# A change to a kernel

A Trainium2 kernel in raw Bass. Each change is traced through the code before it is run; then its result is given, and at the end why.

## The inputs

From the reference program:

~~~python
kernel_name = 'mk_macaron_d1_jaxref_r8_72c62c'
~~~

The reference program's inputs, by name, type and shape:

~~~text
L0_attn_x: float32 [4, 512, 256]
L0_attn_wq_codes: float32 [256, 2048]
L0_attn_wq_scales: float32 [8, 2048]
L0_attn_bq: float32 [2048]
L0_attn_wk_codes: float32 [256, 2048]
L0_attn_wk_scales: float32 [8, 2048]
L0_attn_bk: float32 [2048]
L0_attn_wv_codes: float32 [256, 2048]
L0_attn_wv_scales: float32 [8, 2048]
L0_attn_bv: float32 [2048]
L0_attn_wo_codes: float32 [2048, 256]
L0_attn_wo_scales: float32 [64, 256]
L0_attn_bo: float32 [256]
L0_ffn_router_w: float32 [16, 256]
L0_ffn_gate_w: float32 [16, 256, 128]
L0_ffn_up_w: float32 [16, 256, 128]
L0_ffn_down_w: float32 [16, 128, 256]
L0_ffn_shared_gate_w: float32 [256, 256]
L0_ffn_shared_up_w: float32 [256, 256]
L0_ffn_shared_down_w: float32 [256, 256]
~~~

## The kernel

This version passes the check below. Parts that the changes do not touch are left out, as marked.

~~~python
from contextlib import ExitStack
import concourse.bass as bass
from concourse import mybir
P = 128
F32 = mybir.dt.float32
F32R = mybir.dt.float32r
BF16 = mybir.dt.bfloat16
F16 = mybir.dt.float16
I32 = mybir.dt.int32
U32 = mybir.dt.uint32
ALU = mybir.AluOpType
ACT = mybir.ActivationFunctionType
# ... lines 13 to 16 left out
B, S, D = 4, 512, 256
NTOK = B * S
NT = NTOK // P
KT = D // P
H, HD = 16, 128
QB = S // P
NE, TOPK, FE, FS = 16, 2, 128, 256
HG = 4
NG = H // HG
UNITS = B * H
LN_EPS = 1e-5
ROOT_SEED = float(0x5F3759DF)
SM_SCALE = float(HD) ** -0.5
P_SCALE = 2.0 ** 15
RUNS = 3
SEG = RUNS * NE
REGION = NTOK + P
SPARE = NE * REGION
XROWS = SPARE + P
FILL = P * NE // P
NR = 48
NPAIR = NR // 2
W_SH = KT * 2 * FS + (FS // P) * D
W_EX = KT * 2 * FE + D
CH = W_EX
SH_CHUNKS = W_SH // CH
NCHUNK = SH_CHUNKS + NE
STAGES = 4
RESULTS = 3
EARLY = (1, 2)
FIRST_PRE = 3
SECOND_PRE = 9
PART = 2 * HD
PARTS_G = 4 * HG
C_ID, C_IOTA, C_S = 0, 128, 144
C_T = C_S + SEG + 1
C_FILL = C_T + 2
C_ROW = C_FILL + 2
WORDS = NR // 4
C_NEED = C_ROW + NPAIR + WORDS
C_N = C_NEED + NPAIR
GROUPS = (1, 3) + 5 * (4,)
FIRST_RUN = 4
assert ((QB - 1) * S * TOPK - NE * (P - 1)) / P > 2 * FIRST_RUN - 1
MOST = 20
assert ((QB - 1) * S * TOPK + NE * (P - 1)) // P <= 2 * MOST
BLANKS = -(-(NR - 2 * FIRST_RUN) * P // REGION)
COMBINE_AT = {21: (0, 1, 2), 22: (3, 4, 5), 23: (6, 7)}
SLOW_FROM = 9
O_XT = 0
O_SH = O_XT + 2 * KT * NTOK
O_Z = O_SH + 2 * W_SH
O_SMALL = O_Z + NE * 2 * W_EX
O_T1 = O_Z + 25600
R_WORDS = O_SMALL + 3072
Y_WORDS = NT * D
O_PM = Y_WORDS
O_RAW = O_PM + QB * S
WORK = O_RAW + 3 * CH
def wait(eng, sem, value):
    if value > 0:
        eng.wait_ge(sem, value)
class Carver:
    def __init__(self, tensor, start=0):
        self.t, self.at = tensor, start
    def cut(self, words):
        a = self.t[:, self.at:self.at + words]
        self.at += words
        return a
class Steps:
    def __init__(self, eng, sem):
        self.eng, self.sem, self.n = eng, sem, 0
    def did(self, ins):
        ins.then_inc(self.sem, 1)
        self.n += 1
    def settle(self):
        self.eng.wait_ge(self.sem, self.n)
    def link(self, ins):
        self.did(ins)
# ... lines 96 to 108 stand in the diff
    "wprep q k v s o y q_hi q_lo k_hi k_lo v_hi v_lo max exp sums rsum p_a p_b cast_pool o_hi o_lo y_add sh_out sh_in"
).split()
def build(nc, t):
    with ExitStack() as ctx:
        def sb(name, shape, dt=F32):
            return ctx.enter_context(nc.sbuf_tensor(name, shape, dt))
        m = Views()
        m.X = sb("X", [P, NT, D])
        with nc.sbuf_tensor("under_sh", [P, O_SH], F32), \
             nc.sbuf_tensor("turned0", [P, 2, 2, 2, QB, P], F16) as turned0, \
             nc.sbuf_tensor("under_1", [P, O_T1 - O_SH - QB * S], F32), \
             nc.sbuf_tensor("turned1", [P, 2, 2, 2, QB, P], F16) as turned1:
            m.turned = (turned0, turned1)
        R = sb("R", [P, R_WORDS], F32R)
        work = sb("work", [P, WORK])
        cst = sb("cst", [P, C_N])
        m.cst = cst
        m.ident = cst[:, C_ID:C_ID + P]
        m.iota = cst[:, C_IOTA:C_IOTA + NE]
        m.tri = sb("tri", [P, P], BF16)
        m.one = sb("one", [P, P], BF16)
        m.stats = sb("stats", [P, QB, 6])
        m.mv = sb("mv", [P, NT, 2])
        m.ln = sb("ln", [P, 2, 4, QB])
        m.rstd = sb("rstd", [P, 2, NT])
        m.rw = sb("rw", [P, KT, 2, NE], F32R)
        m.A = sb("A", [P, NT + 1, NE], BF16)
        m.hot = sb("hot", [P, 2, TOPK, QB, NE])
        m.lg = sb("lg", [P, QB, NE])
        m.top = sb("top", [P, QB, 8])
        m.idx = sb("idx", [P, QB, 8], U32)
        m.dl = sb("dl", [P, 3, NT])
        m.wt = sb("wt", [P, TOPK, NT])
        m.pos = sb("pos", [P, TOPK, NT], I32)
        tab = sb("tab", [P, 2 * SEG + 2 + NE + QB])
        runs = sb("runs", [P, QB * NE + 4 * SEG])
        m.tt = sb("tt", [P, 4])
        m.gpos = sb("gpos", [P, TOPK, NT], I32)
        m.fill = sb("fill", [P, 1], I32)
        m.toff = sb("toff", [1, NPAIR], I32)
        m.words = sb("words", [1, WORDS], I32)
        m.need = sb("need", [1, B * RESULTS], I32)
        m.bias = sb("bias", [P, 3, H])
        soft = sb("soft", [P, 3, QB])
        m.mx, m.sm, m.ri = (soft[:, i, :] for i in range(3))
        m.bank = [ctx.enter_context(nc.psum_tensor(f"bank{i}", [P, 512], F32)) for i in range(8)]
# ... lines 155 to 160 left out
        m.any_rows = [R[:, at:at + NT * D].bitcast(F32) for at in (O_XT, O_Z)]
# ... lines 162 to 169 left out
        c = Carver(R, O_Z)
        m.Wv = c.cut(2 * 2 * KT * HG * HD).rearrange("p (g l k n) -> p g l k n", g=2, l=2, k=KT)
        m.V = c.cut(2 * 2 * QB * HG * HD).rearrange("p (i l b n) -> p i l b n", i=2, l=2, b=QB)
        m.Wh = c.cut(HG * 3 * 2 * PART).rearrange("p (h a l n) -> p h a l n", h=HG, a=3, l=2)
        m.qT = c.cut(2 * S).rearrange("p (l n) -> p l n", l=2)
        m.kT = c.cut(2 * S).rearrange("p (l n) -> p l n", l=2)
        m.PT = c.cut(2 * QB * S).rearrange("p (l b n) -> p l b n", l=2, b=QB)
        m.oT = c.cut(2 * S).rearrange("p (l n) -> p l n", l=2)
        assert c.at == O_T1 and O_T1 + QB * S <= R_WORDS and QB * S <= 2 * W_SH
        Yw = work[:, 0:Y_WORDS]
        m.rows = Yw.rearrange("p (t d) -> p t d", t=NT)
        m.sg_later = m.rows[:, NT - 4:NT, :].rearrange("p (j i) d -> p j i d", j=2)
        m.yb = Yw[:, 0:TOPK * QB * D].rearrange("p (b k t d) -> p b k t d", b=1, k=TOPK, t=QB)
        m.xna = Yw[:, TOPK * QB * D:2 * TOPK * QB * D].rearrange("p (b t d) -> p b t d", b=2, t=QB)
        m.pre_raw = Yw[:, 0:2 * W_EX].rearrange("p (b n) -> p b n", b=2)
        m.pre_w = Yw[:, 2 * W_EX:4 * W_EX].rearrange("p (l n) -> p l n", l=2)
        m.bo = Yw[:, 4 * W_EX:4 * W_EX + D]
        Pw = work[:, O_PM:O_RAW]
        m.planes = Pw.bitcast(F16).rearrange("p (q l n) -> p q l n", q=QB, l=2)
        m.tri_one = Pw[:, 0:2 * P]
        m.rwT = Pw[:, 2 * P:2 * P + KT * NE].rearrange("p (k e) -> p k e", k=KT)
        c = Carver(runs)
        m.count = c.cut(QB * NE).rearrange("p (q e) -> p q e", q=QB)
        m.upto = c.cut(SEG).bitcast(I32).rearrange("p (r e) -> p r e", r=RUNS)
        m.length, m.cum, m.ahead = c.cut(SEG), c.cut(SEG), c.cut(SEG)
        c = Carver(tab)
        m.begin, m.shift, m.own, m.skipped = c.cut(SEG + 1), c.cut(SEG), c.cut(NE), c.cut(QB)
        assert CH <= 4 * D
        m.sg_first = Pw[:, 4 * D:4 * D + 2 * S].rearrange("p (j n) -> p j n", j=2)
        c = Carver(Pw)
        m.dnb = c.cut(RESULTS * 2 * D).rearrange("p (b n) -> p b n", b=RESULTS)
        m.hr = c.cut(4 * P).rearrange("p (b j n) -> p b j n", b=2, j=2)
        Rw = work[:, O_RAW:WORK]
        m.stg = [Rw[:, i * CH:(i + 1) * CH] for i in range(3)] + [Pw[:, 0:CH]]
        c = Carver(Rw, 3 * CH - 3 * QB * NE)
        m.lg_sb = c.cut(2 * QB * NE)
        m.rk_sb = c.cut(QB * NE)
        m.hT2 = m.xT[:, :, :, 0:S].rearrange("p l j n -> p j l n")
        m.raw = Rw[:, 0:2 * 4 * PART].rearrange("p (c b n) -> p c b n", c=2, b=4)
        s = {}
        def sem(name):
            s[name] = ctx.enter_context(nc.semaphore(name if len(name) > 2 else f"a_{name}"))
            return s[name]
# ... lines 213 to 218 stand in the diff
        m.y_first = [sem(f"y_first{i}") for i in range(B)]
        m.y_in = [sem(f"y_in{i}") for i in range(B)]
        m.raw_in = [sem(f"raw_in{i}") for i in range(4)]
        m.flipped = [sem(f"flip{h}") for h in range(2)]
        block = ctx.enter_context(nc.Block())
        @block.sync
        def _(sp):
            sync_program(nc, sp, t, m, s)
        @block.gpsimd
        def _(pool):
            pool_program(nc, pool, m, s)
        @block.scalar
        def _(act):
            act_program(nc, act, t, m, s)
        @block.vector
        def _(dve):
            dve_program(nc, dve, m, s)
        @block.tensor
        def _(pe):
            pe_program(nc, pe, m, s)
XS_F = 32 * (NR // NT)
PUT_F = 16 * (NPAIR // RESULTS)
STORE_AT = 11
PART_AT = {13: 0, 15: 1, 17: 2, 19: 3}
COUNT = (2 * QB * NE, 2 * QB * NE + NT * NE)
TABLE = (COUNT[1], COUNT[1] + NPAIR + WORDS)
def chunk_place(m, c):
    if c < SH_CHUNKS:
        return [m.Wsh[:, l, c * CH:(c + 1) * CH] for l in range(2)]
    return [m.We[:, c - SH_CHUNKS, l, :] for l in range(2)]
def shared_banks(f, step):
    if (f, step) == (1, 3):
        return 0, 4
    return (6, 0) if f == 0 and step < EARLY[0] else (0, 6)
def gate_bank(m, f, k):
    late = f == 1 and k >= 2 * EARLY[1]
    return m.bank[(2 if late else 4) + k % 2]
def shared_place(m, f, k):
    if k < 2 * EARLY[f]:
        return m.sg_first[:, k % 2].rearrange("p (i d) -> p i d", i=2)
    return m.sg_later[:, k % 2]
def turned_h(m, f, step):
    return m.hT2 if (f, step) in ((1, 1), (1, 2)) else m.hT
# ... lines 262 to 292 left out
def weight_work():
    work = {1: [("o", 0, 0)], 2: [("o", 0, 1)], 3: [("o", 0, 2)], 4: [("o", 0, 3)]}
    for g in range(1, NG):
        first = 16 * g
        for hh in range(HG):
            at = 4 + hh // 2 if g == 1 else first - 8 + hh // 2
            work.setdefault(at, []).append(("v", g, hh))
        for hh in range(HG):
            work.setdefault(first - HG + hh, []).extend([("q", g, hh), ("k", g, hh)])
        for hh in range(HG):
            work.setdefault(first + max(0, hh - 1), []).append(("o", g, hh))
# ... lines 304 to 312 left out
    return g * PARTS_G + {"v": hh, "q": HG + 2 * hh, "k": HG + 2 * hh + 1, "o": 3 * HG + hh}[kind]
def whole_block(m, u, l, kb):
    return m.turned[u % 2][:, :, :, l, kb, :]
def whole_into(m, l, kb):
    return m.PT[:, l, kb, :].rearrange("p (h q n) -> p h q n", h=2, q=2)
def sync_program(nc, sp, t, m, s):
    def x_load(q):
        sp.dma_start(m.X[:, QB * q:QB * q + QB, :], t["x"][q * S:(q + 1) * S, :]
                     .rearrange("(p t) d -> p t d", p=P)).then_inc(m.x_in[q], 16)
    def chunk(c):
        wait(sp, s["w_lo"], c - STAGES + 1)
        sp.dma_start(m.stg[c % STAGES], t["ffn_w"][:, c * CH:(c + 1) * CH]).then_inc(m.staged[c % STAGES], 16)
    x_load(0)
    x_load(1)
    sp.dma_start(m.cst[:], t["consts"]).then_inc(s["cst_in"], 16)
    sp.dma_start(m.rwT[:], t["router"].rearrange("p (k e) -> p k e", k=KT)).then_inc(s["rw_in"], 16)
    x_load(2)
    sp.dma_start(m.tri_one, t["tri_one"]).then_inc(s["cst_in"], 16)
    chunk(0)
    x_load(3)
    chunk(1)
    chunk(2)
    sp.dma_start(m.bias[:], t["attn_bias"].rearrange("p (a h) -> p a h", a=3)).then_inc(s["b_in"], 16)
    sp.dma_start(m.xs_dram[0][SPARE:XROWS, :], t["empty"][:, 0:D]).then_inc(s["empty"], 16)
    def empty_spare():
        sp.dma_start(m.xs_dram[1][SPARE:XROWS, :], t["empty"][:, 0:D]).then_inc(s["empty"], 16)
    def flip(u, half):
        sp.wait_ge(s["p_a"], QB * u + 2 * half + 2)
        sp.wait_ge(s["p_b"], QB * u + 2 * half + 2)
        wait(sp, s["cast_pool"], 8 * (u - 1))
        sp.dma_start_transpose(m.turned[u % 2][:, half].rearrange("p q l b n -> p (q l b) n"),
                               m.planes[:, 2 * half:2 * half + 2].rearrange("p q l n -> p (q l n)"))\
            .then_inc(m.flipped[half], 16)
    def store(f, p):
        sp.wait_ge(s["r_ev"], NPAIR * f + p + 1)
        if f == 0 and p == FIRST_RUN:
            sp.wait_ge(s["blank"], 16 * BLANKS)
        sp.dma_start(m.y_tiles[2 * p * P:(2 * p + 2) * P, :].rearrange("(j p) d -> p j d", p=P),
                     m.dnb[:, p % RESULTS].rearrange("p (j d) -> p j d", j=2)).then_inc(m.put[p % RESULTS], 16)
    def part(n):
        b = n % 4
        wait(sp, s["wprep"], n - 3)
# ... lines 355 to 365 stand in the diff
                m.toff[0:1, done:done + group], engines=[SP_ENGINE], min_val=0, max_val=(1 << 18) - 1,
                skip_runtime_bounds_check_because="the table ends at the spare tile")
            for p, word in enumerate(words, done):
                places = ((word & 511) * P, (word >> 9) * P)
                for i in (2 * p, 2 * p + 1):
                    if i >= NT:
                        sp.wait_ge(s["r_xt"], NPAIR * f + p - NT // 2 + 1)
                    v = nc.s_assert_within(sp.snap(places[i % 2]), 0, XROWS - P,
                                           skip_runtime_bounds_check_because="the table ends at the spare tile")
                    sp.dma_start(m.rows[:, i % NT, :], m.xs_dram[f][bass.ds(v, P), :]).then_inc(m.xs_in[p % (NT // 2)], 16)
                if p >= STORE_AT:
                    store(f, p - STORE_AT)
                    if f == 0 and p in PART_AT:
                        part(PART_AT[p])
            done += group
        for p in range(NPAIR - STORE_AT, NPAIR):
            store(f, p)
    def presplit(e):
        wait(sp, s["pre_mul"], 2 * (e - 1))
        sp.dma_start(m.pre_raw[:, e % 2, :], t["ffn_w"][:, W_SH + e * W_EX:W_SH + (e + 1) * W_EX])\
            .then_inc(s["pre_in"], 16)
    def presplit_out(e):
        sp.wait_ge(s["pre_mul"], 2 * (e + 1))
        sp.dma_start(m.w_dram[e], m.pre_w.rearrange("p l n -> p (l n)")).then_inc(s["pre_out"], 16)
    sp.wait_ge(s["tri"], 1)
    sp.wait_ge(s["rw"], 2)
    for c in range(3, NCHUNK):
        chunk(c)
    tile_loads(0)
    sp.wait_ge(s["w_lo"], SH_CHUNKS)
    sp.dma_start(m.sh_dram, m.sh_words).then_inc(s["sh_out"], 16)
    for n in range(4, 3 * HG):
        part(n)
    def expert(e):
        sp.dma_start(m.We[:, e].bitcast(F32).rearrange("p l n -> p (l n)"), m.w_dram[e]).then_inc(s["e_in"], 16)
    sp.wait_ge(s["dn"], 2 * QB)
    sp.wait_ge(s["sh_out"], 16)
    for u in range(UNITS):
        flip(u, 0)
        flip(u, 1)
        if u in PRESPLIT:
            presplit_out(PRESPLIT[u])
        for kind, g, hh in WEIGHTS_AT.get(u + 1, ()):
# ... lines 409 to 413 left out
        if u + 1 in PRESPLIT:
            presplit(PRESPLIT[u + 1])
        if u == EMPTY_FROM:
            empty_spare()
        if u == 51:
            sp.wait_ge(s["pre_out"], 16 * NE)
            sp.wait_ge(s["v"], 48)
            expert(0)
        if u == 60:
            sp.wait_ge(s["v"], 64)
            expert(1)
        if u == 61:
            sp.wait_ge(s["o"], UNITS - 4)
            expert(2)
        if u == 62:
            expert(3)
            expert(4)
    sp.wait_ge(s["cast_pool"], 8 * (UNITS - 1))
    sp.dma_start(m.sh_words, m.sh_dram).then_inc(s["sh_in"], 16)
    sp.wait_ge(s["k"], UNITS)
    sp.wait_ge(s["q"], UNITS)
    sp.wait_ge(s["y"], UNITS - 3)
    expert(8)
    sp.wait_ge(s["s"], 4 * UNITS)
    expert(12)
    sp.wait_ge(s["y"], UNITS - 2)
    expert(9)
    sp.wait_ge(s["o"], UNITS)
    for e in (13, 14, 15, 5, 6, 7):
        expert(e)
    sp.wait_ge(s["y"], UNITS - 1)
    expert(10)
    sp.wait_ge(s["y"], UNITS)
    expert(11)
    tile_loads(1)
    for b in range(B):
        out_v = t["out"][b * S:(b + 1) * S, :].rearrange("(p t) d -> p t d", p=P)
        for h in range(2):
            sp.wait_ge(s["comb1"], 2 * b + h + 1)
            if b == B - 1:
                sp.wait_ge(s["x_add"], 4 * QB - 1 + h)
            n = QB * b + 2 * h
            sp.dma_start(out_v[:, 2 * h:2 * h + 2, :], m.X[:, n:n + 2, :]).then_inc(s["out"], 16)
# ... lines 457 to 468 stand in the diff
        nc.gpsimd.indirect_dma_start(
            out=landing(m, f, b, k, i), out_offset=None, in_=m.y_tiles,
            in_offset=bass.IndirectOffsetOnAxis(ap=m.gpos[:, k, n:n + 1], axis=0))\
            .then_inc((m.y_first, m.y_in)[k][b], 16)
    def stored(f, b):
        if b == 0:
            pool.wait_ge(s["need"], f + 1)
        _, counts = nc.values_load_multi_w_load_instructions(
            m.need[0:1, RESULTS * b:RESULTS * (b + 1)], engines=[POOL_ENGINE], min_val=16, max_val=PUT_F * (f + 1))
        for sem, n in zip(m.put, counts):
            pool.wait_ge(sem, n)
            pool.sem_inc(s["there"], 1)
        pool.wait_ge(s["gpos"], TOPK * B * f + TOPK * (b + 1))
    pool.wait_ge(s["cst_in"], 32)
    for q in range(QB):
        pool.wait_ge(s["xn_act0"], QB * (q + 1) - 2)
        pool.wait_ge(s["xn_dve0"], 2)
        pool.wait_ge(s["pos0"], q + 1)
        to_experts(0, q, 0)
        to_experts(0, q, 1)
    pool.wait_ge(s["behind"], 1)
    pool.wait_ge(s["xt_hi0"], KT * QB)
    nc.gpsimd.indirect_dma_start(
        out=m.xs_words[0], out_offset=bass.IndirectOffsetOnAxis(ap=m.fill[:, 0:1], axis=0),
        in_=m.any_rows[0], in_offset=None).then_inc(s["fill0"], 16)
    st = Steps(pool, s["pool_steps"])
    pool.wait_ge(s["b_in"], 16)
    nc.gpsimd.tensor_scalar(m.bias[:, 0, :], m.bias[:, 0, :], SM_SCALE, None, ALU.mult).then_inc(s["bias"], 1)
    nc.gpsimd.tensor_scalar(m.bias[:, 2, :], m.bias[:, 2, :], P_SCALE, None, ALU.mult).then_inc(s["bias"], 1)
    values = [("v", 0, i) for i in range(HG)]
    others = [(a, 0, i) for i in range(HG) for a in "qk"]
    def scaled(kind, g, hh):
        n = part_of(kind, g, hh)
        pool.wait_ge(m.raw_in[n % 4], 16 * (n // 4 + 1))
        codes, scales = m.raw[:, 0, n % 4, :], m.raw[:, 1, n % 4, :]
        if kind == "q":
            st.link(nc.gpsimd.tensor_scalar(scales, scales, SM_SCALE, None, ALU.mult))
        st.link(nc.gpsimd.tensor_tensor(codes, codes, scales, ALU.mult))
    def halved(kind, g, hh):
        codes = m.raw[:, 0, part_of(kind, g, hh) % 4, :]
        if kind == "v":
            wait(pool, s["v"], 16 * g - 16)
            hi, lo = (m.Wv[:, g % 2, l, :, hh * HD:(hh + 1) * HD] for l in range(2))
            src = codes.rearrange("p (k n) -> p k n", k=KT)
        else:
            hi, lo = (m.Wh[:, hh, "qko".index(kind), l, :] for l in range(2))
# ... lines 515 to 524 left out
    def casts(u):
        for half in range(2):
            pool.wait_ge(m.flipped[half], 16 * (u + 1))
        wait(pool, s["o"], u)
        for kb, l in ((0, 0), (0, 1), (1, 0), (1, 1), (2, 0), (2, 1), (3, 0), (3, 1)):
            cast(u, l, kb)
    def presplit(e):
        pool.wait_ge(s["pre_in"], 16 * (e + 1))
        wait(pool, s["pre_out"], 16 * e)
        src = m.pre_raw[:, e % 2, :]
        hi, lo = (m.pre_w[:, l, :].bitcast(F32R) for l in range(2))
        nc.gpsimd.tensor_copy(hi, src).then_inc(s["pre_mul"], 1)
        pool.wait_ge(s["pre_mul"], 2 * e + 1)
        nc.gpsimd.tensor_tensor(lo, src, m.pre_w[:, 0, :], ALU.subtract).then_inc(s["pre_mul"], 1)
    pool.wait_ge(s["blank"], 16 * BLANKS)
    stored(0, 0)
    pool.wait_ge(s["gu"], 2)
    for j in range(TOPK * QB):
        pool.wait_ge(s["r_ev"], SLOW_FROM + j)
        fetch(0, 0, j)
    for value in values:
        scaled(*value)
    pool.wait_ge(s["r_dn"], NPAIR)
    halved(*values[0])
    stored(0, 1)
    pool.wait_ge(s["r_xt"], MOST)
    for j in range(TOPK * QB):
        fetch(0, 1, j)
        if j < HG - 1:
            halved(*values[j + 1])
        else:
            weights(*others[j - HG + 1])
    stored(0, 2)
    pool.wait_ge(s["gu"], 6)
    for j in range(TOPK * QB):
        fetch(0, 2, j)
        if j < HG - 1:
            weights(*others[HG + 1 + j])
    def normalize(q):
        pool.wait_ge(s["rstd1"], q + 1)
        for i in range(QB * q, QB * q + QB):
            nc.gpsimd.tensor_scalar(m.rows[:, i, :], m.X[:, i, :], m.mv[:, i, 0:1], m.rstd[:, 0, i:i + 1],
                                    ALU.subtract, ALU.mult).then_inc(s["xn_pool1"], 1)
        pool.wait_ge(s["xn_pool1"], QB * (q + 1))
    rank = m.rk_sb.rearrange("p (t e) -> p t e", e=NE).unsqueeze(1).broadcast_to([P, TOPK, QB, NE])
    def positions(q):
        g, hot = nc.gpsimd, m.hot[:, q % 2]
        pool.wait_ge(s["rk_sb"], q + 1)
        st.link(g.tensor_tensor(hot, hot, rank, ALU.mult))
        for n in (8, 4, 2, 1):
            st.link(g.tensor_tensor(hot[:, :, :, 0:n], hot[:, :, :, 0:n], hot[:, :, :, n:2 * n], ALU.add))
# ... lines 576 to 584 stand in the diff
    for t in range(1, UNITS + 1):
        casts(t - 1)
        for part in WEIGHTS_AT.get(t, ()):
            weights(*part)
        if t == 1:
            stored(0, 3)
            pool.wait_ge(s["gu"], 8)
        for j in FETCH_LAST.get(t, ()):
            fetch(0, 3, j)
        for b in BIAS_O.get(t, ()):
            if b == 0:
                pool.wait_ge(s["bo_in"], 16)
            pool.wait_ge(s["y_add"], B)
            xb = m.X[:, QB * b:QB * b + QB, :]
            nc.gpsimd.tensor_tensor(xb, xb, m.bo.unsqueeze(1).broadcast_to([P, QB, D]), ALU.add).then_inc(s["bo"], 1)
        if t in PRESPLIT:
            presplit(PRESPLIT[t])
        if t == 55:
            pool.wait_ge(s["pre_out"], 16 * NE)
            pool.wait_ge(s["bo"], B)
            normalize(0)
        if t == 59:
            normalize(1)
        if t == 60:
            positions(0)
            pool.wait_ge(s["posp"], 1)
            scatters(0, range(2))
        if t == 61:
            scatters(0, range(2, 6))
        if t == 62:
            normalize(2)
            scatters(0, range(6, 8))
        if t == 63:
            positions(1)
            pool.wait_ge(s["posp"], 2)
            scatters(1, range(3))
    scatters(1, range(3, 8))
    pool.wait_ge(s["pos1"], 1)
    to_experts(1, 2, 0)
    to_experts(1, 2, 1)
    pool.wait_ge(s["pos1"], 2)
    pool.wait_ge(s["xn_act1"], 2)
    pool.wait_ge(s["xn_dve1"], 2)
    to_experts(1, 3, 0)
    to_experts(1, 3, 1)
    pool.wait_ge(s["behind"], 2)
    pool.wait_ge(s["e_in"], 16 * NE)
    nc.gpsimd.indirect_dma_start(
        out=m.xs_words[1], out_offset=bass.IndirectOffsetOnAxis(ap=m.fill[:, 0:1], axis=0),
        in_=m.any_rows[1], in_offset=None).then_inc(s["fill1"], 16)
    pool.wait_ge(s["need"], 2)
    _, counts = nc.values_load_multi_w_load_instructions(
        m.need[0:1, 0:RESULTS * B], engines=[POOL_ENGINE], min_val=16, max_val=2 * PUT_F)
    def gathers(b, first):
        for sem, n in zip(m.put, counts[RESULTS * b:RESULTS * (b + 1)]):
            pool.wait_ge(sem, n)
            pool.sem_inc(s["there"], 1)
# ... lines 642 to 654 stand in the diff
    X, bank = m.X, m.bank
    lnact = [0]
    def rstd(ph, q):
        ln = m.ln[:, q % 2]
        act.wait_ge(s[f"ve{ph}"], q + 1 - (ph == "a"))
        nc.scalar.activation(ln[:, 1, :], ln[:, 0, :], ACT.Ln).then_inc(s["lnact"], 1)
        lnact[0] += 1
        act.wait_ge(s["lnact"], lnact[0])
        nc.scalar.activation(ln[:, 1, :], ln[:, 1, :], ACT.Exp, scale=-0.5).then_inc(s["lnact"], 1)
        lnact[0] += 1
    def normalize(ph, q, dst, tiles):
        act.wait_ge(s[f"rstd{ph}"], q + 1)
        for i in tiles:
            nc.scalar.activation(dst[:, i, :], X[:, QB * q + i, :], ACT.Identity,
                                 bias=m.rstd[:, 1, QB * q + i:QB * q + i + 1],
                                 scale=m.rstd[:, 0, QB * q + i:QB * q + i + 1]).then_inc(s[f"xn_act{ph}"], 1)
    def xt_hi(ph, q, kt, bk):
        act.wait_ge(s[f"xt{ph}"], KT * q + kt + 1)
        if ph == "a" and q in (2, 3):
            act.wait_ge(s["comb0"], q + 1)
        nc.scalar.activation(m.xT[:, 0, kt, q * S:(q + 1) * S], bank[bk][:], ACT.Copy).then_inc(s[f"xt_hi{ph}"], 1)
    rows_of = lambda q: m.rows[:, QB * q:QB * q + QB, :]
    split = iter(range(NCHUNK))
    def split_hi(count):
        for _, c in zip(range(count), split):
            act.wait_ge(m.staged[c % STAGES], 16 * (c // STAGES + 1))
            nc.scalar.activation(chunk_place(m, c)[0], m.stg[c % STAGES], ACT.Copy).then_inc(s["w_hi"], 1)
    def shared(f, k):
        act.wait_ge(s["gu"], 2 * QB * f + k + 1)
        wait(act, s["h_lo"], 2 * QB * f + k - 1)
        nc.scalar.activation(shared_place(m, f, k), halves(gate_bank(m, f, k)[:]), ACT.Silu).then_inc(s["silu"], 1)
    def shared_hi(f, k):
        act.wait_ge(s["h"], 2 * QB * f + k + 1)
        if (f, k // 2) == (1, 3):
            act.wait_ge(s["r_dn"], 2 * NPAIR)
        else:
            wait(act, s["dn"], 2 * QB * f + 2 * (k // 2))
        nc.scalar.activation(halves(turned_h(m, f, k // 2)[:, k % 2, 0, :]), shared_place(m, f, k), ACT.Copy).then_inc(s["h_hi"], 1)
    def tiles(f):
        for p in range(-1, NPAIR + 2):
            if p + 1 < NPAIR:
                b = (p + 1) % 2
                act.wait_ge(s["r_xt"], NPAIR * f + p + 2)
                wait(act, s["r_gu"], NPAIR * f + p)
# ... lines 699 to 703 left out
            if 0 <= p < NPAIR:
                b = p % 2
                act.wait_ge(s["r_gu"], NPAIR * f + p + 1)
                wait(act, s["r_ht"], NPAIR * f + p - 1)
# ... lines 708 to 711 left out
            if 0 <= p - 1 < NPAIR:
                b = (p - 1) % 2
                act.wait_ge(s["r_ht"], NPAIR * f + p)
                wait(act, s["r_dn"], NPAIR * f + p - 2)
# ... lines 716 to 722 left out
            if 0 <= p - 2:
                b = (p - 2) % RESULTS
                act.wait_ge(s["r_dn"], NPAIR * f + p - 1)
                wait(act, m.put[b], PUT_F * f + 16 * ((p - 2) // RESULTS))
                nc.scalar.activation(m.dnb[:, b], bank[6 + p % 2][:], ACT.Copy).then_inc(s["r_ev"], 1)
# ... lines 728 to 735 left out
    normalize(0, 0, rows_of(0), (0, 1))
# ... lines 737 to 740 left out
    for r0 in range(2 * FIRST_RUN * P, NR * P, REGION):
        r1 = min(r0 + REGION, NR * P)
        nc.scalar.dma_start(m.y_tiles[r0:r1, :].rearrange("(p a) d -> p (a d)", p=P),
                            t["empty"][:, 0:(r1 - r0) // P * D]).then_inc(s["blank"], 16)
    normalize(0, 1, rows_of(1), range(QB))
# ... lines 746 to 748 left out
    normalize(0, 2, rows_of(2), range(QB))
    xt_his(0, 2, 0)
    rstd(0, 3)
    normalize(0, 3, rows_of(3), range(QB))
# ... lines 753 to 780 left out
    def v_hi(n, bk=0):
        act.wait_ge(s["v"], n + 1)
        wait(act, s["o"], 4 * (n // 4) - 4)
        nc.scalar.activation(m.V[:, n // 4 % 2, 0, n % 4, :], bank[bk][:], ACT.Copy).then_inc(s["v_hi"], 1)
    def qk_hi(bk, dst, name, u, which):
        h = HG * group_of(u) + u % HG
        act.wait_ge(s[name], u + 1)
        wait(act, s["s"], 4 * u)
        nc.scalar.activation(dst[:, 0, :], bank[bk][:], ACT.Identity, bias=m.bias[:, which, h:h + 1],
                             scale=1.0).then_inc(s[f"{name}_hi"], 1)
    def exp_(u, qb):
        act.wait_ge(s["max"], 4 * u + (qb + 1))
        wait(act, s["rsum"], 2 * (u - 1) + qb // 2 + 1)
# ... lines 794 to 800 left out
    def p_a(u, qb):
        act.wait_ge(s["rsum"], 2 * u + qb // 2 + 1)
        wait(act, m.flipped[qb // 2], 16 * u)
        nc.scalar.activation(m.planes[:, qb, 0, :], s_bank(m, qb)[:], ACT.Copy, scale=m.ri[:, qb:qb + 1])\
            .then_inc(s["p_a"], 1)
    def o_hi(u):
        h = HG * group_of(u) + u % HG
        act.wait_ge(s["o"], u + 1)
        wait(act, s["y"], u)
        nc.scalar.activation(m.oT[:, 0, :], bank[1][:], ACT.Identity, bias=m.bias[:, 2, h:h + 1],
                             scale=1.0).then_inc(s["o_hi"], 1)
    def extra(event, bk):
# ... lines 813 to 815 left out
        elif kind in ("Ta", "T1"):
            xt_hi(kind[1], *at, bk)
        elif kind == "L1":
            act.wait_ge(s["lg1"], at[0] + 1)
            wait(act, s["l_read1"], at[0])
            nc.scalar.activation(m.lg_sb, bank[bk][:, 0:2 * QB * NE], ACT.Copy).then_inc(s["lg_sb"], 1)
        else:
            act.wait_ge(s["rank1"], at[0] + 1)
            wait(act, s["posp"], at[0])
# ... lines 825 to 878 left out
    normalize("1", 3, rows_of(3), (2, 3))
# ... lines 880 to 894 left out
def dve_program(nc, dve, m, s):
# ... lines 896 to 925 left out
    def rstd_step(u, step):
# ... lines 927 to 935 left out
        elif step == 1:
            st.settle()
            st.did(v_.tensor_tensor(b, a, r0, ALU.mult))
        elif step == 2:
# ... lines 940 to 973 left out
    iota = m.iota.unsqueeze(1).unsqueeze(1).broadcast_to([P, TOPK, QB, NE])
# ... lines 975 to 986 left out
    def marked(f, q):
# ... lines 988 to 995 left out
        best = m.idx[:, :, 0:TOPK].rearrange("p t k -> p k t").unsqueeze(3).broadcast_to([P, TOPK, QB, NE])
# ... lines 997 to 999 left out
    def positions(f, q, rank):
        hot = m.hot[:, q % 2]
        dve.wait_ge(s[f"rank{f}"], q + 1)
        st.link(v_.tensor_tensor(hot, hot, rank.unsqueeze(1).broadcast_to([P, TOPK, QB, NE]), ALU.mult))
# ... lines 1004 to 1017 left out
    def behind():
        st.link(v_.scalar_tensor_tensor(out=m.own, in0=m.iota, scalar=c1[:, C_FILL:C_FILL + 1],
                                        in1=count[:, QB - 1, :], op0=ALU.is_equal, op1=ALU.mult))
        st.link(v_.reduce_sum(m.tt[:, 0:1], m.own, AX_X))
        v_.tensor_scalar(m.fill[:], m.tt[:, 0:1], c1[:, C_FILL + 1:C_FILL + 2], float(D), ALU.add, ALU.mult)\
            .then_inc(s["behind"], 1)
    def shifts():
# ... lines 1025 to 1028 left out
        last = SEG - NE
        st.did(v_.tensor_copy(m.shift[:, 0:1], at[:, 0:1]))
        st.did(v_.tensor_tensor(m.shift[:, 1:NE], at[:, 1:NE], at[:, last:SEG - 1], ALU.subtract))
        st.did(v_.tensor_tensor(m.shift[:, NE:SEG], at[:, NE:SEG], at[:, 0:last], ALU.subtract))
    def needs(f):
# ... lines 1034 to 1045 left out
        st.link(v_.reduce_max(m.tt[:], ends, AX_X))
        over = flat[:, 0:B * NPAIR].rearrange("p (b n) -> p b n", b=B)
        st.link(v_.tensor_tensor(over, m.tt[:].unsqueeze(2).broadcast_to([P, B, NPAIR]),
# ... lines 1049 to 1051 left out
        v_.tensor_scalar(m.need[:], stores[0:1, :], 16.0, float(PUT_F * f), ALU.mult, ALU.add).then_inc(s["need"], 1)
    def in_tiles(f, k, q):
# ... lines 1054 to 1065 left out
        v_.tensor_tensor(m.gpos[:, k, tokens], m.pos[:, k, tokens], m.skipped, ALU.add).then_inc(s["gpos"], 1)
    def tables(f):
        past, off = m.tt[:, 0:1], m.tt[:, 1:2]
# ... lines 1069 to 1081 left out
        st.link(v_.reduce_sum(m.tt[:, 3:4], ahead, AX_X))
        v_.tensor_scalar(off, m.tt[:, 3:4], c1[:, C_T + 1:C_T + 2], float(SPARE), ALU.add, ALU.min)\
            .then_inc(s["tt"], 1)
    def tables_row(f):
        dve.wait_ge(s["row"], f + 1)
# ... lines 1087 to 1107 left out
    def shared_add(f, step):
        for i in range(2):
            dve.wait_ge(s["dn"], 2 * QB * f + 2 * step + i + 1)
            x2 = X[:, QB * step + 2 * i:QB * step + 2 * i + 2, :].rearrange("p t d -> p (t d)")
            v_.scalar_tensor_tensor(out=x2, in0=bank[shared_banks(f, step)[1] + i][:], scalar=0.5, in1=x2, op0=ALU.mult, op1=ALU.add)\
                .then_inc(s["x_add"], 1)
    def tiles(f):
        for p in range(-1, NPAIR + 1):
# ... lines 1116 to 1124 left out
            if f == 1 and p == 1:
                shared_add(1, 1)
# ... lines 1127 to 1135 left out
            if p - 2 in range(B * TOPK):
                in_tiles(f, p % TOPK, (p - 2) // TOPK)
            if p == B * TOPK + 2:
# ... lines 1139 to 1151 left out
    def combine_block(f, b, k, i):
        if i == 0:
            dve.wait_ge((m.y_first, m.y_in)[k][b], 16 * QB * (f + 1))
# ... lines 1155 to 1164 left out
        elif f == 0 and k == 1 and i == QB - 1:
# ... lines 1166 to 1231 left out
    shared_add(0, 0)
    tables_row(0)
    behind()
# ... lines 1235 to 1247 left out
    shared_add(0, 1)
# ... lines 1249 to 1267 left out
    def max_(u, qb):
        dve.wait_ge(s["s"], 4 * u + (qb + 1))
        wait(dve, s["exp"], 4 * u + qb - 3)
        v_.reduce_max(m.mx[:, qb:qb + 1], s_bank(m, qb)[:], AX_X, negate=True).then_inc(s["max"], 1)
    def rsum(u, half):
# ... lines 1273 to 1275 left out
        wait(dve, s["p_a"], done - 4)
        wait(dve, s["p_b"], done - 4)
        v_.reciprocal(m.ri[:, pair], m.sm[:, pair]).then_inc(s["rsum"], 1)
    def p_b(u, qb):
        dve.wait_ge(s["p_a"], 4 * u + (qb + 1))
        wait(dve, m.flipped[qb // 2], 16 * u)
# ... lines 1282 to 1295 left out
    def extra(event, bk):
# ... lines 1297 to 1299 left out
        elif kind in ("Ta", "T1"):
# ... lines 1301 to 1327 left out
    shared_add(0, 2)
# ... lines 1329 to 1338 left out
    shared_add(0, 3)
# ... lines 1340 to 1379 left out
            between(u, 1)
            p_b(u, 3)
            if u in LATE:
                extra(LATE[u], 2)
            between(u, 2)
            between(u, 3)
        if 5 <= u < UNITS and u % 4 == 1:
            y_add(u // 4 - 1)
        if u in STATS_END:
            ph, q = STATS_END[u]
            dve.wait_ge(s["y_add"], 13 + q)
            st.settle()
            statistics(ph, q)
            variance(ph, q)
        if u == UNITS:
            choose(1, 2, lg4(bank[3][:, 0:2 * QB * NE]))
    positions(1, 2, K0)
    y_add(UNITS // 4 - 1)
    dve.wait_ge(s["y_add"], UNITS // 4)
    st.settle()
    statistics("1", 3)
    variance("1", 3)
    rstd("1", 3)
    dve.wait_ge(s["rstd1"], QB)
    normalize("1", 3, m.rows[:, 3 * QB:4 * QB, :], (0, 1))
    xt_los("1", 3, 2)
    shared_mul(1, 0)
    choose(1, 3, L0)
    shared_mul(1, 1)
    positions(1, 3, K0)
    counted(1, CNT)
    tables(1)
    tables_row(1)
    behind()
    counted_first(CNT)
    shared_lo(1, 0)
    shared_lo(1, 1)
    shared_mul(1, 2)
    shared_mul(1, 3)
    shared_add(1, 0)
    tiles(1)
    shared_lo(1, 5)
    combine_half(1, 1, 0)
# ... lines 1423 to 1431 stand in the diff
    st.settle()
    shared_add(1, 3)
    combine_half(1, 3, 1)
def product(nc, out, pairs, first=True):
    n = len(pairs)
    for i, (ah, al, bh, bl) in enumerate(pairs):
        nc.tensor.matmul(out, ah, bh, start=(i == 0 and first), stop=False)
        nc.tensor.matmul(out, ah, bl, start=False, stop=False)
        last = nc.tensor.matmul(out, al, bh, start=False, stop=(i == n - 1))
    return last
def pe_program(nc, pe, m, s):
    bank, xT, ident = m.bank, m.xT, m.ident
    def transposed(ph, q, kt, bk, src):
        for i in range(QB):
            last = nc.tensor.transpose(bank[bk][:, i * P:(i + 1) * P], src[:, i, kt * P:(kt + 1) * P], ident)
        last.then_inc(s[f"xt{ph}"], 1)
    rows_of = lambda q: m.rows[:, QB * q:QB * q + QB, :]
    xna = lambda b: m.xna[:, b % 2]
    def logits(f, q, out):
        n = 2 * NE
        for kt in range(KT):
            pe.wait_ge(s[f"xt_lo{f}"], KT * q + kt + 1)
            both, hi = m.rw[:, kt].rearrange("p l e -> p (l e)"), m.rw[:, kt, 0, :]
            for i in range(QB):
                tok = slice(q * S + i * P, q * S + (i + 1) * P)
                if kt == 0:
                    nc.tensor.matmul(out[:, i * n:(i + 1) * n], xT[:, 0, kt, tok], both, start=i == 0, stop=False)
                nc.tensor.matmul(out[:, i * n:i * n + NE], xT[:, 1, kt, tok], hi, start=False, stop=False)
                if kt > 0:
                    last = nc.tensor.matmul(out[:, i * n:(i + 1) * n], xT[:, 0, kt, tok], both, start=False,
                                            stop=i == QB - 1)
        last.then_inc(s[f"lg{f}"], 1)
    def ranks(f, q, out):
        pe.wait_ge(s[f"hot{f}"], q + 1)
        flat = m.A[:].rearrange("p t e -> p (t e)")
        at = (1 + QB * q) * NE
        nc.tensor.matmul(out, m.tri[:], flat[:, at:at + 64], start=True, stop=False)
        for back in range(QB * q + QB, 1, -1):
            a = max(0, back - 1 - QB * q) * NE
            nc.tensor.matmul(out[:, a:64], m.one[:], flat[:, at - back * NE + a:at - back * NE + 64],
                             start=False, stop=False)
        nc.tensor.matmul(out, m.one[:], flat[:, at - NE:at - NE + 64], start=False, stop=True)\
            .then_inc(s[f"rank{f}"], 1)
    def counts(f, out):
        nc.tensor.matmul(out, m.one[:], m.A[:].rearrange("p t e -> p (t e)")[:, NE:(NT + 1) * NE], start=True, stop=True)\
            .then_inc(s["cnt"], 1)
    def tables_row(f):
        pe.wait_ge(s["tt"], f + 1)
        at, row = TABLE[0], m.cst[:, C_ROW:C_ROW + NPAIR + WORDS]
        nc.tensor.matmul(bank[2][0:1, at:at + NPAIR], m.tt[:, 1:2], row[:, 0:NPAIR], start=True, stop=True)
        nc.tensor.matmul(bank[2][0:1, at + NPAIR:TABLE[1]], m.tt[:, 0:1], row[:, NPAIR:], start=True, stop=True)\
            .then_inc(s["row"], 1)
    Wg = [m.Wsh[:, l, 0:W_SH - 2 * D].rearrange("p (k g n) -> p k g n", k=KT, g=2) for l in range(2)]
    Wd = [m.Wsh[:, l, W_SH - 2 * D:W_SH].rearrange("p (j n) -> p j n", j=2) for l in range(2)]
    def gate_up(f, k):
        step, j = k // 2, k % 2
        wait(pe, s["h"], 2 * QB * f + k - 1)
        tok = slice(step * S, (step + 1) * S)
        for g, out in ((0, gate_bank(m, f, k)), (1, bank[shared_banks(f, step)[0] + j])):
            last = product(nc, out[:], [(Wg[0][:, kt, g, j * P:(j + 1) * P], Wg[1][:, kt, g, j * P:(j + 1) * P],
                                         xT[:, 0, kt, tok], xT[:, 1, kt, tok]) for kt in range(KT)])
        last.then_inc(s["gu"], 1)
    def down(f, step):
        pe.wait_ge(s["h_lo"], 2 * QB * f + step * 2 + 2)
        h_ = turned_h(m, f, step)
        for i in range(2):
            if (f, step) != (1, 3):
                wait(pe, s["x_add"], 2 * QB * f + 2 * (step - 1) + i + 1)
            for qb in (2 * i, 2 * i + 1):
                tok = slice(qb * P, (qb + 1) * P)
                last = product(nc, bank[shared_banks(f, step)[1] + i][:, (qb % 2) * D:(qb % 2 + 1) * D],
                               [(h_[:, j, 0, tok], h_[:, j, 1, tok], Wd[0][:, j, :], Wd[1][:, j, :])
                                for j in range(2)])
            last.then_inc(s["dn"], 1)
# ... lines 1506 to 1511 left out
    def tiles(f, word):
        def expert(tile):
            return pe.snap((word[tile // 4] >> (6 * (tile % 4))) & (NE - 1), min_val=0, max_val=NE - 1)
        for p in range(-1, NPAIR + 2):
            if p + 1 < NPAIR:
                b = (p + 1) % 2
                wait(pe, s["r_xlo"], NPAIR * f + p)
                if f == 1 and p < 1:
                    pe.wait_ge(s["h"], 2 * QB + p + 4)
                pe.wait_ge(m.xs_in[(p + 1) % (NT // 2)], XS_F * f + 32 * ((p + 1) // (NT // 2) + 1))
                for j in range(2):
                    i = 2 * (p + 1) + j
                    for kt in range(KT):
                        at = (j * KT + kt) * P
                        last = nc.tensor.transpose(bank[b][:, at:at + P], m.rows[:, i % NT, kt * P:(kt + 1) * P], ident)
                last.then_inc(s["r_xt"], 1)
            if 0 <= p < NPAIR:
# ... lines 1529 to 1532 left out
                elif p == 0:
                    pe.wait_ge(s["e_in"], 16 * NE)
                pe.wait_ge(s["r_xlo"], NPAIR * f + p + 1)
                wait(pe, s["r_h"], NPAIR * f + p - 1)
                for j in range(2):
                    gu = [[m.We[:, bass.ds(es[j], 1), l, kt * 2 * FE:(kt + 1) * 2 * FE].rearrange("p a n -> p (a n)")
                           for l in range(2)] for kt in range(KT)]
                    last = product(nc, bank[2 + b][:, j * 2 * FE:(j + 1) * 2 * FE],
                                   [(m.xsT[:, b, 0, j, kt * P:(kt + 1) * P], m.xsT[:, b, 1, j, kt * P:(kt + 1) * P],
                                     gu[kt][0], gu[kt][1]) for kt in range(KT)])
                last.then_inc(s["r_gu"], 1)
                if f == 1 and p == 0:
                    down(1, 1)
            if 0 <= p - 1 < NPAIR:
                b = (p - 1) % 2
                pe.wait_ge(s["r_h"], NPAIR * f + p)
                wait(pe, s["r_hlo"], NPAIR * f + p - 2)
                for j in range(2):
                    last = nc.tensor.transpose(bank[4 + b][:, j * P:(j + 1) * P], m.hr[:, b, j, :], ident)
                last.then_inc(s["r_ht"], 1)
            if f == 1 and p in (NPAIR - 1, NPAIR):
                gate_up(1, 4 + p - NPAIR + 1)
            if 0 <= p - 2:
# ... lines 1556 to 1560 left out
                wait(pe, s["r_ev"], NPAIR * f + p - 3)
                for j in range(2):
                    dw = [m.We[:, bass.ds(es[j], 1), l, KT * 2 * FE:W_EX].rearrange("p a n -> p (a n)")
                          for l in range(2)]
                    last = product(nc, bank[6 + b][:, j * D:(j + 1) * D],
                                   [(m.hrT[:, b, 0, j * P:(j + 1) * P], m.hrT[:, b, 1, j * P:(j + 1) * P],
                                     dw[0], dw[1])])
                last.then_inc(s["r_dn"], 1)
# ... lines 1569 to 1571 left out
    def first(q):
        pe.wait_ge(s["xn_act0"], QB * (q + 1) - 2)
        pe.wait_ge(s["xn_dve0"], 2)
        for kt in range(KT):
            wait(pe, s["xt_lo0"], KT * (q - 1) + kt + 1)
            transposed("0", q, kt, kt, rows_of(q))
    def first_logits(q):
        wait(pe, s["l_read0"], q)
        logits(0, q, L0)
    def first_ranks(q):
        wait(pe, s["pos0"], q)
        ranks(0, q, K0)
    first(0)
    pe.wait_ge(s["rw"], 2)
    first_logits(0)
    first(1)
# ... lines 1588 to 1590 left out
    first(2)
# ... lines 1592 to 1595 left out
    first(3)
# ... lines 1597 to 1609 left out
    pe.wait_ge(s["r_ev"], NPAIR)
# ... lines 1611 to 1627 left out
        it, jb = n // 4, n % 4
# ... lines 1629 to 1634 left out
    def scores(u, qb):
        wait(pe, s["p_b"], 4 * (u - 1) + qb + 1)
# ... lines 1637 to 1649 left out
    def out_proj(u):
# ... lines 1651 to 1653 left out
        if hh == 0:
            wait(pe, s["y_add"], u // 4)
# ... lines 1656 to 1663 left out
    def extra(event, bk):
# ... lines 1665 to 1667 left out
        elif kind == "Ta":
# ... lines 1669 to 1671 left out
        elif kind == "T1":
            q, kt = at
            pe.wait_ge(s["xn_pool1"], QB * (q + 1))
            transposed("1", q, kt, bk, rows_of(q))
        elif kind == "L1":
# ... lines 1677 to 1679 left out
    def read(event):
# ... lines 1681 to 1683 left out
        elif kind == "V":
            pe.wait_ge(s["v_lo"], at[0] + 1)
        elif kind in ("Ta", "T1"):
            pe.wait_ge(s["xt_lo" + kind[1]], KT * at[0] + at[1] + 1)
        elif kind == "L1":
# ... lines 1689 to 1719 left out
    for u in range(1, PERIODS):
# ... lines 1721 to 1727 left out
        if u + 1 < UNITS:
            prepared(u + 1)
            wait(pe, s["o_lo"], u - 1)
# ... lines 1731 to 1758 left out
    transposed("1", 3, 0, 2, rows_of(3))
    pe.wait_ge(s["pos1"], 1)
    transposed("1", 3, 1, 3, rows_of(3))
# ... lines 1762 to 1774 left out
    pe.wait_ge(s["r_ev"], 2 * NPAIR)
# ... lines 1776 to 1792 left out
def kernel(**inputs):
# ... lines 1794 to 1817 left out
    arrays = {
# ... lines 1819 to 1821 left out
        "empty": np.zeros((P, REGION // P * D), np.float32),
# ... lines 1823 to 1836 left out
~~~

## The check

Each version is built for the chip and then run in the instruction-level simulator with its race detector on. The run must end, and the outputs must be finite and agree with the reference within bounds. A version can fail by a data race, a semaphore race, a deadlock, NaN or inf, wrong values, a read of memory that it has not written, or a refusal by the build. The simulator fills memory that was never written with NaN and refuses most reads of bytes that still belong to an earlier tile.

## Change 1, to the kernel above

~~~diff
--- before.py
+++ after.py
@@ -96,13 +96,16 @@
         self.settle()
 class Views:
     pass
+LANES = 4
+TURNS = TOPK * NT // LANES
+EARLY_TURNS = TOPK * (NT - QB) // LANES
 SEMAPHORES = (
     "cst_in rw_in rw tri b_in bo_in bo bias w_hi w_lo e_in dv av pool_steps "
     "pre_in pre_mul pre_out "
     "rstd0 rstda rstd1 ve0 vea ve1 lnact xn_act0 xn_acta xn_act1 xn_dve0 xn_dvea xn_dve1 xn_pool1 "
     "xt0 xta xt1 xt_hi0 xt_hia xt_hi1 xt_lo0 xt_loa xt_lo1 "
     "lg0 lg1 lg_sb rk_sb l_read0 l_read1 hot0 hot1 e2 rank0 rank1 cnt pos0 pos1 posp "
-    "tt row behind need there blank fill0 gpos empty fill1 scat0 scat_3 toff0 toff1 "
+    "tt row behind need there blank fill0 gpos empty fill1 toff0 toff1 "
     "gu silu h h_hi h_lo dn x_add "
     "r_xt r_xhi r_xlo r_gu r_silu r_h r_ht "
     "r_hhi r_hlo r_dn r_ev comb0 comb1 out "
@@ -213,6 +216,7 @@
         for name in SEMAPHORES:
             sem(name)
         m.x_in = [sem(f"x_in{i}") for i in range(QB)]
+        m.lane = [sem(f"lane{i}") for i in range(LANES)]
         m.staged = [sem(f"staged{i}") for i in range(STAGES)]
         m.xs_in = [sem(f"xs_in{i}") for i in range(NT // 2)]
         m.put = [sem(f"put{i}") for i in range(RESULTS)]
@@ -355,11 +359,13 @@
         sp.dma_start(m.raw[:, :, b, :], t["parts"][n].rearrange("p (c n) -> p c n", c=2)).then_inc(m.raw_in[b], 16)
     def tile_loads(f):
         sp.wait_ge(s[f"toff{f}"], 1)
-        sp.wait_ge(s["scat0"], 16 * TOPK * (NT - QB) * (f + 1))
+        for lane in m.lane:
+            sp.wait_ge(lane, 16 * (TURNS * f + EARLY_TURNS))
         done = 0
         for group in GROUPS:
             if done == FIRST_RUN:
-                sp.wait_ge(s["scat_3"], 16 * TOPK * QB * (f + 1))
+                for lane in m.lane:
+                    sp.wait_ge(lane, 16 * TURNS * (f + 1))
                 sp.wait_ge(s["empty"], 32 if f else 16)
                 sp.wait_ge(s[f"fill{f}"], 16)
             _, words = nc.values_load_multi_w_load_instructions(
@@ -457,12 +463,17 @@
     sp.wait_ge(s["out"], 2 * 16 * B)
 def pool_program(nc, pool, m, s):
     rows_of = lambda q: m.rows[:, QB * q:QB * q + QB, :]
+    def turn_of(f, q, j):
+        n = TOPK * QB * q + j
+        return m.lane[n % LANES], TURNS * f + n // LANES
     def to_experts(f, q, k):
         for i in range(QB):
             n = QB * q + i
+            lane, turn = turn_of(f, q, QB * k + i)
+            wait(pool, lane, 16 * turn)
             nc.gpsimd.indirect_dma_start(
                 out=m.xs_dram[f], out_offset=bass.IndirectOffsetOnAxis(ap=m.pos[:, k, n:n + 1], axis=0),
-                in_=rows_of(q)[:, i, :], in_offset=None).then_inc(s["scat0" if q < QB - 1 else "scat_3"], 16)
+                in_=rows_of(q)[:, i, :], in_offset=None).then_inc(lane, 16)
     def fetch(f, b, j):
         k, i = j // QB, j % QB
         n = QB * b + i
@@ -576,9 +587,11 @@
         g.tensor_copy(m.pos[:, :, QB * q:QB * q + QB], hot[:, :, :, 0]).then_inc(s["posp"], 1)
     def place(q, k, i):
         n = QB * q + i
+        lane, turn = turn_of(1, q, QB * k + i)
+        wait(pool, lane, 16 * turn)
         nc.gpsimd.indirect_dma_start(
             out=m.xs_dram[1], out_offset=bass.IndirectOffsetOnAxis(ap=m.pos[:, k, n:n + 1], axis=0),
-            in_=rows_of(q)[:, i, :], in_offset=None).then_inc(s["scat0" if q < QB - 1 else "scat_3"], 16)
+            in_=rows_of(q)[:, i, :], in_offset=None).then_inc(lane, 16)
     def scatters(q, js):
         for j in js:
             place(q, j // QB, j % QB)
@@ -642,13 +655,13 @@
         pool.wait_ge(s["gpos"], TOPK * B + TOPK * (b + 1))
         for j in range(TOPK * QB):
             if first is not None:
-                pool.wait_ge(s["r_ev"], NPAIR + first + j // 2)
+                pool.wait_ge(s["r_ev"], NPAIR + first + (j if b == 0 else j // 2))
             fetch(1, b, j)
     pool.wait_ge(s["gu"], 2 * QB + 4)
     gathers(0, SLOW_FROM)
-    gathers(1, SLOW_FROM + 7)
+    gathers(1, SLOW_FROM + 8)
     pool.wait_ge(s["r_xt"], NPAIR + MOST)
-    gathers(2, SLOW_FROM + 11)
+    gathers(2, SLOW_FROM + 12)
     pool.wait_ge(s["gu"], 2 * QB + 6)
     gathers(3, None)
 def act_program(nc, act, t, m, s):
@@ -1423,9 +1436,9 @@
     combine_half(1, 1, 1)
     shared_mul(1, 6)
     shared_mul(1, 7)
-    shared_add(1, 2)
     shared_lo(1, 6)
     shared_lo(1, 7)
+    shared_add(1, 2)
     combine_half(1, 2, 0)
     combine_half(1, 2, 1)
     combine_half(1, 3, 0)
~~~

### Trace

1. Hunks in order.
 - Constants `LANES`, `TURNS`, `EARLY_TURNS`; semaphores `scat0` and `scat_3` leave the list.
 - Four semaphores `lane0..lane3` are made.
 - `tile_loads` waits on the lanes instead of `scat0`/`scat_3`.
 - `to_experts` gains `turn_of` and a wait, and increments a lane.
 - `place` gets the same.
 - `gathers`: `r_ev` thresholds change for b = 0, 1, 2.
 - Tail of `dve_program`: `shared_add(1, 2)` moves behind `shared_lo(1, 6)` and `shared_lo(1, 7)`.

2. Constants. NT = 2048/128 = 16, TOPK = 2, QB = 4. `TURNS` = 2·16/4 = 8 and `EARLY_TURNS` = 2·12/4 = 6, both exact. The listed names come to 115, and the per-index lists before the change to 33, so 148 semaphores plus 4 minus 2 gives 150. The Trainium skill's overview gives 256 per core. `lane0` clashes with no other printed name.

3. Lane numbering, `n = TOPK * QB * q + j`. For f = 0: q=0, j=0 gives n=0, lane 0, turn 0, and `wait` skips a zero. q=0, j=4 (k=1, i=0) gives n=4, lane 0, turn 1, wait 16. q=1, j=3 gives n=11, lane 3, turn 2, wait 32. q=3, j=7 gives n=31, lane 3, turn 7, wait 112. Each lane gets 8 scatters, final value 128. For f = 1: n=0 is turn 8, wait 128; n=31 is turn 15, wait 240; final value 256.

4. Is the issue order in f = 1 also ascending in n? `scatters(0, range(2))`, `range(2, 6)`, `range(6, 8)`, then `scatters(1, range(3))`, `range(3, 8)`, then `to_experts(1, 2, 0)`, `(1, 2, 1)`, `(1, 3, 0)`, `(1, 3, 1)`. With `place(q, j // QB, j % QB)` the value `QB * k + i` is j again. That is n = 0..31 in order, so each turn's wait equals exactly the sum of the earlier increments on its lane.

5. Can a lane wait be met by the wrong increments? The DMA page warns that two DMAs in flight on one semaphore can fill each other's counts. Here the seventh scatter of a lane is not issued until that lane reads 96, so 96 proves that six have fully landed. SP waits 16·(8f+6) = 96 and 224, which covers n < 24, hence q = 0..2. At `done == FIRST_RUN` (1+3 = 4) it waits 128 and 256. No mixed increment is possible.

6. Are the rows that SP overwrites free? The loads for p = 0..3 write `m.rows` 0..7, whose scatter readers, those of q = 0 and 1, are covered by 96. Rows 8..15 come from p = 4 on, after 128. `xs_dram[f]` reads from p = 4 on also follow all scatters. The first four pairs read with q ≤ 2 landed, the same set as the old `scat0` count. For `sg_later` (rows 12..15), f = 0 has EARLY 1, so k ≥ 2 is later work; the PE tail holds `pe.wait_ge(s["r_ev"], NPAIR)`, though the calls around it are left out. In f = 1 `gate_up(1, 4)` sits at p = NPAIR-1, whose transposes follow the tile loads.

7. Can Pool's new waits hang? A wait depends only on an earlier scatter issued by the same Pool program, and that DMA's own issue was already past its waits. Completion needs no further Pool instruction. Pool may block briefly in t = 61..63, and `casts` follow. No cycle.
Could an omitted line still name `scat0`? The users printed are all converted; the omitted ones cannot be judged.

8. Scatter next to scatter: destinations are token rows of distinct positions; the new waits only add order. Their offset columns `m.pos[:, k, n:n+1]` for q are not rewritten by `positions(q+1)`, which writes columns QB·(q+1) onward. The f = 1 rewrite of q = 0 comes long after the f = 0 lanes reached 128, since `tile_loads(0)` feeds everything that follows.

9. `gathers`. b=0: 24+9+j = 33..40 (before 33..36). b=1: 24+17+j//2 = 41..44. b=2: 24+21+j//2 = 45..48. b=3 has none. `r_ev` totals 2·24 = 48, so 48 is reachable. Every threshold is equal or later than before, so a landing place is never entered sooner.

10. Do later gathers close a cycle? `COMBINE_AT` names pairs 21, 22, 23 for blocks 0..7; if those run inside DVE `tiles` (lines left out), block 4 at p = 22 waits `y_in[0]`, now needing `r_ev` 40, the evacuation of pair 15. That needs `r_dn` of pair 15, whose vector work lies well before p = 22. ACT also waits `m.put[b]` for the store of pair 12; SP issues it at load p = 23, after `r_xt` ≥ 24+16, i.e. pair 15 transposed, which precedes its down product. Closed. The last, `r_ev` 48, needs DVE `tiles(1)` only; `combine_half(1, 1, 0)` comes after `tiles(1)`, and b = 2 later still. The b = 1 gathers stop at 44. PE `gate_up(1, 4)` and `(1, 5)` wait `h` 11 and 12, given by `shared_mul(1, 0..3)` before `tiles(1)`.

11. The move on DVE. New order: `shared_mul(1, 7)`, `shared_lo(1, 6)`, `shared_lo(1, 7)`, `shared_add(1, 2)`, `combine_half(1, 2, 0)`. Does PE need this add before feeding it? `down(1, 2)` waits `h_lo` 14, reached by `shared_lo(1, 5)`, and `x_add` 11 and 12, reached by `shared_add(1, 1)`. `down(1, 3)` skips the `x_add` wait. So `dn` 13 and 14 arrive irrespective of `shared_add(1, 2)`.

12. Do `shared_lo(1, 6)` and `(1, 7)` lean on the `dn` 14 wait that used to precede them? `turned_h(1, 3)` is `m.hT`, while step 2 reads `m.hT2`. ACT's `shared_hi(1, 6)` waits `h` 15 and `r_dn` 48, not `dn`, so the design already fills `hT` while step 2 is undrained. Banks too: step 3's down product goes to 4 and 5, step 2's stays in 6 and 7 until the add reads it. No overwrite.

13. Same-engine read after write: the add writes `X` tiles 8..11 and `combine_half(1, 2, 0)` now follows directly. The VectorE page says the DRAIN after every op does not make this safe. `shared_add` signals `x_add`, which neither `st.settle()` nor ACT's `h_hi` covers, so the printed waits around the old intervening `shared_lo` supplied no order either. SP stores b = 2 on `comb1` alone, which suggests the combine itself waits on `x_add`; its lines 1155 to 1164 are left out. Moving the add nearer exposes nothing in the printed waits that was closed before, but this stays the least certain spot.

14. `x_add` order is kept: 12, then 14 from step 2, then 16 from step 3; SP's waits 15 and 16 still denote step 3's adds. The sum into `X` is the same.

15. Weighing: the lanes strengthen the ordering, thresholds stay within 48, and the DVE move meets no reverse dependency. The riskiest new access is the combine's read of `X` straight after `shared_add(1, 2)`, whose deciding wait is unseen. For SP's tile loads over scattered rows, the closing line is SP's own `sp.wait_ge(lane, 16 * (TURNS * f + EARLY_TURNS))`, whose partial count `wait(pool, lane, 16 * turn)` makes exact. The forecast is a pass.

Verdict before the run: it passes the check (chance of passing: 84 in 100).

### Result

The version passed the check.

## Why change 1 passed

A near version failed with a semaphore race:

~~~text
SemaphoreRace: Pool (I-2011) waits for semaphore $165 scat0 >= 16, which can be met by Pool (I-1999) (incremented it to 16) and also by Pool (I-2008) (incremented it to 64): on hardware the wait may pass after either.
~~~

From that version to this one (the hunks that bear on the fault; 3 others are left out):

~~~diff
--- before.py
+++ after.py
@@ -98,4 +97,7 @@
 class Views:
     pass
+LANES = 4
+TURNS = TOPK * NT // LANES
+EARLY_TURNS = TOPK * (NT - QB) // LANES
 SEMAPHORES = (
     "cst_in rw_in rw tri b_in bo_in bo bias w_hi w_lo e_in dv av pool_steps "
@@ -215,4 +217,5 @@
             sem(name)
         m.x_in = [sem(f"x_in{i}") for i in range(QB)]
+        m.lane = [sem(f"lane{i}") for i in range(LANES)]
         m.staged = [sem(f"staged{i}") for i in range(STAGES)]
         m.xs_in = [sem(f"xs_in{i}") for i in range(NT // 2)]
@@ -357,9 +360,11 @@
     def tile_loads(f):
         sp.wait_ge(s[f"toff{f}"], 1)
-        sp.wait_ge(s["scat0"], 16 * TOPK * (NT - QB) * (f + 1))
+        for lane in m.lane:
+            sp.wait_ge(lane, 16 * (TURNS * f + EARLY_TURNS))
         done = 0
         for group in GROUPS:
             if done == FIRST_RUN:
-                sp.wait_ge(s["scat_3"], 16 * TOPK * QB * (f + 1))
+                for lane in m.lane:
+                    sp.wait_ge(lane, 16 * TURNS * (f + 1))
                 sp.wait_ge(s["empty"], 32 if f else 16)
                 sp.wait_ge(s[f"fill{f}"], 16)
@@ -459,25 +464,18 @@
 def pool_program(nc, pool, m, s):
     rows_of = lambda q: m.rows[:, QB * q:QB * q + QB, :]
-    def room(f, q, j):
-        early, last = TOPK * (NT - QB), TOPK * QB
-        n = last * q + j - IN_FLIGHT
-        if 0 <= n < early:
-            pool.wait_ge(s["scat0"], 16 * (early * f + n + 1))
-        elif n >= early:
-            pool.wait_ge(s["scat_3"], 16 * (last * f + n - early + 1))
+    def turn_of(f, q, j):
+        n = TOPK * QB * q + j
+        return m.lane[n % LANES], TURNS * f + n // LANES
     def to_experts(f, q, k):
         for i in range(QB):
             n = QB * q + i
-            room(f, q, QB * k + i)
+            lane, turn = turn_of(f, q, QB * k + i)
+            wait(pool, lane, 16 * turn)
             nc.gpsimd.indirect_dma_start(
                 out=m.xs_dram[f], out_offset=bass.IndirectOffsetOnAxis(ap=m.pos[:, k, n:n + 1], axis=0),
-                in_=rows_of(q)[:, i, :], in_offset=None).then_inc(s["scat0" if q < QB - 1 else "scat_3"], 16)
+                in_=rows_of(q)[:, i, :], in_offset=None).then_inc(lane, 16)
     def fetch(f, b, j):
         k, i = j // QB, j % QB
         n = QB * b + i
-        if k == 1:
-            pool.wait_ge(m.y_first[b], 16 * QB * f + 16 * (i + 1))
-        elif b > 0:
-            pool.wait_ge(m.y_in[b - 1], 16 * QB * f + 16 * (i + 1))
         nc.gpsimd.indirect_dma_start(
             out=landing(m, f, b, k, i), out_offset=None, in_=m.y_tiles,
@@ -590,8 +588,9 @@
     def place(q, k, i):
         n = QB * q + i
-        room(1, q, QB * k + i)
+        lane, turn = turn_of(1, q, QB * k + i)
+        wait(pool, lane, 16 * turn)
         nc.gpsimd.indirect_dma_start(
             out=m.xs_dram[1], out_offset=bass.IndirectOffsetOnAxis(ap=m.pos[:, k, n:n + 1], axis=0),
-            in_=rows_of(q)[:, i, :], in_offset=None).then_inc(s["scat0" if q < QB - 1 else "scat_3"], 16)
+            in_=rows_of(q)[:, i, :], in_offset=None).then_inc(lane, 16)
     def scatters(q, js):
         for j in js:
~~~

The riskiest change makes a running count on the scatter semaphore mean "this scatter has landed". The near version's `IN_FLIGHT` is not printed; the message's 16 and 64 fit a value of 4. With it, `room(0, 0, 4)` gives n = 0 and waits `scat0` >= 16. By then j = 0..3 have been issued, and all four increment `scat0`. The message shows this: the wait for 16 can be met by I-1999 (to 16) or I-2008 (to 64, that is 4 · 16). I-1999 is likely the first scatter and I-2008 the fourth.

The deciding rule comes from the message and from the Trainium skill's DMA page: DMAs in flight on one semaphore can fill each other's counts, so a wait for only some of them needs one semaphore per in-flight slot, or another order that puts the uncounted increments after the wait or after the counted ones.

This version has `m.lane[n % LANES]` and `wait(pool, lane, 16 * turn)`. Scatter n = 4 waits for 16 on `lane0`, where only n = 0 has been issued, and n = 31 waits for 112 on `lane3` after seven scatters. In f = 1 the waits run from 128 to 240 because Pool issues n = 0..31 in order. SP's partial waits of 96 and 224 are exact too, since a lane's next scatter is issued only after that count. The passing kernel before the change had no such wait between scatters. SP waited on the separate totals of `scat0` (24 · 16 = 384 in f = 0) and `scat_3`.

The trace in hindsight. The forecast was right. Steps 3 to 5 decided it: each turn's wait equals the sum of all earlier increments on its lane, and the next scatter is issued only after that sum. This is the property that the near version lacked.

Step 13 rested on left-out lines of `combine_block` and guessed that they wait on `x_add`. Steps 6 and 10 also leaned partly on left-out lines, and step 7 left open whether an omitted line names `scat0`. The pass settles for the simulator that the build finds every name, that the later `r_ev` thresholds do not hang, and that the moved `shared_add(1, 2)` is ordered. Behaviour on a chip was not run.

To carry over. When waits are added between DMAs that are issued several deep, check for each wait that every increment on that semaphore which it does not count is ordered after the wait or after the increments that it counts. Rotating over one semaphore per in-flight slot gives this if the issue order matches the slot numbering.
